# A change to a kernel

A Trainium2 kernel in raw Bass. Each change is traced through the code before it is run; then its result is given, and at the end why.

## The inputs

From the reference program:

~~~python
kernel_name = 'mk_vit_tower_d1_tok_img256_r4_f01844'
~~~

The reference program's inputs, by name, type and shape:

~~~text
x: float32 [128, 64, 64, 3]
L0_tok_fc0_w: float32 [3, 32]
L0_tok_fc0_b: float32 [32]
L0_tok_ln0_g: float32 [32]
L0_tok_ln0_b: float32 [32]
L0_tok_w1r: float32 [4, 32, 32, 12, 12]
L0_tok_w1i: float32 [4, 32, 32, 12, 12]
L0_tok_w2r: float32 [4, 32, 32, 12, 12]
L0_tok_w2i: float32 [4, 32, 32, 12, 12]
L0_tok_conv_w: float32 [4, 32, 32]
L0_tok_conv_b: float32 [4, 32]
L0_tok_ln_g: float32 [4, 32]
L0_tok_ln_b: float32 [4, 32]
L0_tok_fc1_w: float32 [32, 128]
L0_tok_fc1_b: float32 [128]
L0_tok_fc2_w: float32 [128, 64]
L0_tok_fc2_b: float32 [64]
L0_tok_fc3_w: float32 [64, 1]
L0_tok_fc3_b: float32 [1]
L0_attn_Wq: float32 [64, 64]
L0_attn_bq: float32 [64]
L0_attn_Wk: float32 [64, 64]
L0_attn_bk: float32 [64]
L0_attn_Wv: float32 [64, 64]
L0_attn_bv: float32 [64]
L0_attn_Wo: float32 [64, 64]
L0_attn_bo: float32 [64]
L0_ffn_gamma: float32 [64]
L0_ffn_beta: float32 [64]
L0_ffn_Wr: float32 [64, 8]
L0_ffn_br: float32 [8]
L0_ffn_W1: float32 [8, 64, 128]
L0_ffn_b1: float32 [8, 128]
L0_ffn_W2: float32 [8, 128, 64]
L0_ffn_b2: float32 [8, 64]
~~~

## The kernel

This version passes the check below. Parts that the changes do not touch are left out, as marked.

~~~python
import concourse.bass as bass
from concourse import mybir
from contextlib import ExitStack
B, HH, WW, CH, LAYERS, M = 128, 64, 64, 32, 4, 12
QUADS = B // 4
KX = M + 1
MODES = KX * M
COMP = 4
EPS = 1e-5
F1, F2 = 128, 64
OCH = 4
ROUNDS = 2 * (CH // OCH)
# ... lines 13 to 19 stand in the diff
STORED = ("stem", "layer")
MIXED = ("layer", "head")
def vit_tower(nc, x, p, cst, out, scratch):
    f32, i32, f32r = mybir.dt.float32, mybir.dt.int32, mybir.dt.float32r
    ALU, ACT, AX = mybir.AluOpType, mybir.ActivationFunctionType, mybir.AxisListType
    xmodes, ymodes, hstore, tok, fc0_rows = scratch
    ctx = ExitStack()
    with ctx:
        def sb(name, shape, dt=f32):
            return ctx.enter_context(nc.sbuf_tensor(name, shape, dt))
        def sem(name):
            return ctx.enter_context(nc.semaphore(name))
        wslot = sb("wslot", [128, MODES, COMP, CH])
        big = sb("big", [128, B * MODES])
        taken = [0]
        def carve(n):
            at = taken[0]
            taken[0] += n
            assert taken[0] <= B * MODES
            return big[:, at:at + n]
        h_in = [carve(2048) for _ in range(2)]
        h_new = [carve(2048) for _ in range(2)]
        y_sb = [carve(512) for _ in range(8)]
        y_sq = [carve(512) for _ in range(2)]
        h_px = [carve(512) for _ in range(4)]
        ss, rstd = (carve(128).rearrange("p (j n) -> p j n", j=2) for _ in range(2))
        var, nt = carve(64), carve(64)
        t_w = carve(2048).rearrange("p (j n) -> p j n", j=2)
        z_first = carve(1024)
        mix_sum = carve(24)
        gelu1 = [h_new[0][:, 512 * i:512 * i + 512] for i in range(4)]
        gelu2 = [h_new[1][:, 512 * i:512 * i + 512] for i in range(4)]
        tok_sb = t_w.rearrange("p j (i g b h) -> p j i g b h", i=2, g=2, b=4)
        with nc.sbuf_tensor("mix_room", [128, 5120], f32) as mix_room:
            pass
        z_hl = sb("z_hl", [128, 2, 2, 1024], f32r)
        x_hl = sb("x_hl", [128, 2, 512], f32r)
        xm = [mix_room[:, 0:32 * LOW_K * M].rearrange("p (i m) -> p i m", i=32),
              mix_room[:, 32 * LOW_K * M:32 * MODES].rearrange("p (i m) -> p i m", i=32)]
        y_st = sb("y_st", [128, 3 * COMP, 4, CH])
        y_kt = sb("y_kt", [128, 2, RUN])
        fw_sb = sb("fw_sb", [128, 2 * RUN])
        x_out = sb("x_out", [128, COMP, KX, M])
        z_kx = [z_first, sb("z_second", [128, 1024])[:, :]]
        w1_raw = sb("w1_raw", [128, OCH, M * M])
        w2_raw = sb("w2_raw", [128, OCH, M * M])
        xt = [t[:, :, :].rearrange("p o m -> p (o m)")[:, 0:512] for t in (w1_raw, w2_raw)]
        x_in = h_in[1][:, 0:384].rearrange("p (i w) -> p i w", i=2)
        x_cur = h_in[1][:, 384:776].rearrange("p (i g w) -> p i g w", i=2, g=4)
        x_tr = h_in[1][:, 776:1288]
        fc0_bd = h_in[1][:, 1288:1800]
        conv_w = h_in[0][0:32, 0:LAYERS * 32].rearrange("p (l c) -> p l c", l=LAYERS)
        fc0_c = h_in[0][0:4, 128:160]
        fc0_t = h_in[0][0:32, 160:164]
        c_center = h_in[0][0:32, 192:224]
        ident = sb("ident", [128, 128])
        c_fwh = sb("c_fwh", [128, 32])
        c_fww = sb("c_fww", [128, 32])
        c_inw = sb("c_inw", [128, 2, 2, 32])
        c_inh = sb("c_inh", [128, 64])
        c_sign = sb("c_sign", [128, 8])
        conv_bd = sb("conv_bd", [128, LAYERS, 128])
        conv_now = sb("conv_now", [128, 128])
        bias_row = sb("bias_row", [1, LAYERS * 32])
        bias_now = sb("bias_now", [1, 32])
        one_row = sb("one_row", [1, 32])
        g_all = sb("g_all", [128, 2, 5])
        g_now = sb("g_now", [128, 2])
        fc1_w = sb("fc1_w", [128, F1])
        fc1_b = sb("fc1_b", [128, 1])
        fc2_w = sb("fc2_w", [128, F2])
        fc2_b = sb("fc2_b", [128, 1])
        fc3_w = sb("fc3_w", [128, 32])
        fc3_b = sb("fc3_b", [128, 1])
        def bank(name, shape=[128, 512]):
            return ctx.enter_context(nc.psum_tensor(name, shape, f32))
        ps_y, ps_t1, ps_t2 = bank("ps_y", [128, 2, 512]), bank("ps_t1"), bank("ps_t2")
        ps_s, ps_f = bank("ps_s", [128, 2, 512]), bank("ps_f", [128, 2, 512])
        ps = [ps_y[:, 0, :], ps_y[:, 1, :], ps_t1[:, :], ps_t2[:, :]]
        s = {n: sem(n) for n in (
# ... lines 100 to 106 stand in the diff
        h_loaded = [s["h_loaded0"], s["h_loaded1"]]
        h_stored = [s["h_stored0"], s["h_stored1"]]
        tok_stored = [s["tok_stored0"], s["tok_stored1"]]
        x_half = [s["x_low"], s["x_high"]]
        x_first = [s["first_low"], s["first_high"]]
        primed = []
        def wait(eng, name, value):
            if isinstance(value, int) and value <= 0:
                return
            which = s[name] if isinstance(name, str) else name
            eng.wait_ge(which, value + sum(start for other, start in primed if other is which))
        def then(eng, name, value):
            wait(eng, name, value)
            if not isinstance(value, int):
                eng.nop(nofuse=True)
        def modes_wanted(half, seq, chunk, ph):
            return KX * (seq - 1) + (LOW_K if half == 0 else KX), 16 * (QUADS * ph + 8 * chunk + 8)
        def modes_part(half, chunk, c):
            m0, m1 = (0, LOW_K * M) if half == 0 else (LOW_K * M, MODES)
            src = xmodes[8 * chunk:8 * chunk + 8].rearrange("q (i c) (a m) -> a c (q i) m", i=4, a=COMP)
            dst = xm[half][32 * c:32 * c + 32, :, :]
            if c < 2:
                return [(dst, src[c][:, :, m0:m1])]
            return [(dst.rearrange("p (s i) m -> p i s m", i=2)[:, image],
                     src[c].rearrange("p (s i) m -> p i s m", i=2)[:, 1 - image, :, m0:m1]) for image in range(2)]
        def weight_views(slot, cols):
            dst = wslot[:, M:MODES, slot, cols].rearrange("p (k m) o -> p o k m", m=M)
            return dst, w2_raw[:, :, :].rearrange("p o (k m) -> p o k m", m=M)[:, :, ::-1, :]
        block = ctx.enter_context(nc.Block())
        LAST = QUADS * LAYERS
        def quads(eng, body, unroll=False):
            def rest(ph, kind, nxt):
                for base, slots in ((8, (0, 3)), (16, (1, 2))):
                    if unroll:
                        for q in range(base, base + 8):
                            body(QUADS * ph + q, q, kind, kind, kind, kind, ph, mixed=KX * 4 * ph, slots=slots)
                    else:
                        with eng.Fori(base, base + 8) as q:
                            body(QUADS * ph + q, q, kind, kind, kind, kind, ph, mixed=KX * 4 * ph, slots=slots)
                for q in range(24, 32):
                    chunk, part = (q - 24) // 4, q % 4
                    body(QUADS * ph + q, q, kind, kind, kind, nxt if q == 31 else kind, ph, part=part, chunk=chunk,
                         seq=4 * ph + chunk)
            def begin(ph, old, kind):
                for q in range(2):
                    body(QUADS * ph + q, q, kind, old if q == 0 else kind, old, kind, ph, part=q, chunk=2, seq=4 * ph - 2)
            def second(ph, kind):
# ... lines 154 to 163 left out
            with eng.Fori(1, LAYERS - 1) as ph:
                second(ph, "layer")
                rest(ph, "layer", "layer")
                begin(ph + 1, "layer", "layer")
            second(LAYERS - 1, "layer")
            rest(LAYERS - 1, "layer", "head")
            begin(LAYERS, "layer", "head")
            second(LAYERS, "head")
# ... lines 172 to 215 left out
        a = {n: sem("a_" + n) for n in (
            "const", "in", "h", "nrm", "nrmt", "nrmtc", "q", "k", "v", "qc", "kc", "vc", "s", "d2", "dist", "dm", "p", "pn", "pt",
            "ptc", "at", "atc", "o", "feat", "featt", "feattc", "logit", "ex", "exc", "w", "wt", "wtc", "up", "bc", "g", "gw",
            "down", "yc", "yt", "out", "stored", "step", "ones", "qb2",
# ... lines 220 to 242 left out
        def attention_sync(sp):
            def load(it):
                then(sp, a["h"], it)
# ... lines 246 to 249 left out
            def store(it):
                then(sp, a["out"], it + 1)
# ... lines 252 to 267 left out
        def attention_tensor(pe):
# ... lines 269 to 284 left out
            def experts(i, t0, t1):
                for t in range(t0, t1):
# ... lines 287 to 289 left out
                    if t % 2 == 0:
                        wait(pe, a["gw"], i * 2 * E + t - 1)
                        wait(pe, a["g"], i * 2 * E + t)
                        for half in range(2):
                            r = slice(D * half, D * half + D)
                            mm(ps[half][:, :], w1_pair[r, e // 2, :], feat_t[r, 512 * c:512 * c + 512], start=True, stop=True
# ... lines 296 to 310 left out
            def attention(it, both):
                bank_a, bank_b = ps_s[:, 0, :], ps_f[:, 0, :]
                pe.wait_ge(a["in"], 32 * it + 32)
                then(pe, a["w"], it)
# ... lines 315 to 326 left out
                then(pe, a["nrmtc"], it + 1)
# ... lines 328 to 335 left out
                then(pe, a["qc"], it + 1)
# ... lines 337 to 339 left out
                then(pe, a["kc"], it + 1)
# ... lines 341 to 355 left out
                then(pe, a["ptc"], it + 1)
# ... lines 357 to 438 left out
        def attention_vector(dve, newton):
# ... lines 440 to 446 left out
            def experts(i, t0, t1):
                for t in range(t0, t1):
# ... lines 449 to 451 left out
                    v_.tensor_tensor(hidw[t % 2], hid[t % 2], ps[2][:, :], ALU.mult).then_inc(a["gw"], 1)
# ... lines 453 to 458 left out
            def add_sum(i):
                wait(dve, a["yt"], i + 1)
                v_.tensor_tensor(o_tok, ps[2][:, :], o_tok, ALU.add).then_inc(a["out"], 1)
            def attention(it, both):
                c = [0]
                def link(ins):
                    c[0] += 1
                    ins.then_inc(a["step"], 1)
                    dve.wait_ge(a["step"], it * DVE_STEPS + c[0])
                def norm(dst, src, t):
                    link(v_.tensor_reduce(a_mean, groups(src), AX.X, ALU.add))
                    link(v_.tensor_scalar(a_mean, a_mean, 1.0 / D, None, ALU.mult))
# ... lines 471 to 473 left out
                    link(v_.tensor_tensor(sqr, cen, cen, ALU.mult))
                    link(v_.tensor_reduce(a_var, groups(sqr), AX.X, ALU.add))
                    if both and t is not None:
                        experts(it - 1, t + 1, t + 2)
                    v_.tensor_scalar(a_var, a_var, 1.0 / D, EPS, ALU.mult, ALU.add).then_inc(a["step"], 1)
                    newton(dve, a["step"], it * DVE_STEPS + c[0] + 1, a_rs, a_nt, a_var)
                    c[0] += 12
                    dve.wait_ge(a["step"], it * DVE_STEPS + c[0])
                    return v_.tensor_tensor(groups(dst), groups(cen), spread(a_rs), ALU.mult)
# ... lines 483 to 490 left out
                v_.tensor_tensor(groups(v_tok), groups(s_flat[0:D, :]), row(v_b, D, 2 * PAIRS), ALU.add).then_inc(a["vc"], 1)
# ... lines 492 to 499 left out
                link(v_.tensor_reduce(a_var, groups(prob), AX.X, ALU.add))
                link(v_.reciprocal(a_rs, a_var))
                v_.tensor_tensor(groups(pnorm), groups(prob), spread(a_rs), ALU.mult).then_inc(a["pn"], 1)
# ... lines 503 to 505 left out
                link(v_.tensor_tensor(h_res, ps_s[:, 0, :], h_tok, ALU.add))
                link(v_.tensor_tensor(groups(h_res), groups(h_res), row(o_b), ALU.add))
# ... lines 508 to 513 left out
                link(v_.tensor_tensor(groups(feat), groups(nrm2), row(gamma), ALU.mult))
                v_.tensor_tensor(groups(feat), groups(feat), row(beta), ALU.add).then_inc(a["feat"], 1)
# ... lines 516 to 518 left out
                link(v_.tensor_tensor(groups(logit, E), groups(ps_s[:, 0, 0:PAIRS * E], E), row(r_b), ALU.add))
# ... lines 520 to 524 left out
                link(v_.tensor_tensor(groups(ties, E * E), groups(ties, E * E), row(lower), ALU.mult))
                link(v_.tensor_tensor(beats, beats, ties, ALU.add))
                link(v_.tensor_reduce(wfull, four(beats), AX.X, ALU.add))
# ... lines 528 to 530 left out
                link(v_.scalar_tensor_tensor(wfull, wfull, 1.5, expw, ALU.is_lt, ALU.mult))
                link(v_.tensor_reduce(a_var, groups(wfull, E), AX.X, ALU.add))
                link(v_.reciprocal(a_rs, a_var))
                v_.tensor_tensor(groups(wfull, E), groups(wfull, E), spread(a_rs, E), ALU.mult).then_inc(a["w"], 1)
# ... lines 535 to 538 left out
            dve.wait_ge(s["y_done"], 8 * QUADS * (LAYERS + 1))
# ... lines 540 to 545 left out
            for half in range(2):
                last = v_.tensor_copy(w1_pair[D * half:D * half + D, :, :],
                                      e_w1.rearrange("p (e t) h -> p t e h", t=2)[:, half])
# ... lines 549 to 552 left out
        def _(sp):
# ... lines 554 to 561 left out
            for half in range(2):
                r = slice(64 * half, 64 * half + 64)
                plain.append((c_fwh[r, :], cst["fwd_h"][0:64, 0:32]))
                for wh in range(2):
                    plain.append((c_fww[64 * half + 32 * wh:64 * half + 32 * wh + 32, :], cst["fwd_w"][0:32, wh, 0:32]))
# ... lines 567 to 580 left out
            def load_x(n):
                then(sp, "x_ready", n)
# ... lines 583 to 595 left out
            def load_h(n, q, j, after):
                then(sp, h_stored[j], 16 * (n - QUADS + 1))
                then(sp, "y_done", after)
                sp.dma_start(h_in[j], hstore[bass.ds(q, 1), :, j, :].rearrange("a p n -> (a p) n")
                             ).then_inc(h_loaded[j], 16)
            def load_y(n, q, chunks):
                then(sp, "ymodes_stored", 256 * chunks)
                then(sp, "iw_done", 2 * (n - QUADS))
# ... lines 604 to 608 left out
            def store_h(n, q, j):
                then(sp, "act_done", 8 * n + 4 * j + 4)
                sp.dma_start(hstore[bass.ds(q, 1), :, j, :].rearrange("a p n -> (a p) n"), h_new[j]
                             ).then_inc(h_stored[j], 16)
            def store_modes(n, q):
                then(sp, "xout_done", n + 1)
                sp.dma_start(xmodes[bass.ds(q, 1)].rearrange("a p n -> (a p) n"),
                             x_out[:, :, :, :].rearrange("p a k m -> p (a k m)")).then_inc(s["xmodes_stored"], 16)
            def load_part(half, seq, chunk, ph):
                mixed, stored = modes_wanted(half, seq, chunk, ph)
                then(sp, "mix_done", mixed)
                then(sp, "xmodes_stored", stored)
                for c in range(COMP):
                    for dst, src in modes_part(half, chunk, c):
                        sp.dma_start(dst, src).then_inc(x_half[half], 16)
            def store_part(part, seq, chunk):
                k0, kn = PARTS[part]
                then(sp, "mix_read", KX * seq + k0 + kn)
# ... lines 627 to 632 left out
            def store_tok(n, q, j):
                then(sp, "tok_done", 4 * (n - LAST) + 2 * j + 2)
                for wh in range(2):
                    for pr in range(2):
                        r = 32 * (2 * wh + pr)
                        sp.dma_start(tok[bass.ds(4 * q + 2 * j, 2), 2 * pr:2 * pr + 2, 512 * wh:512 * wh + 512].rearrange("i r n -> r i n"),
                                     t_w[r:r + 2, j, :].rearrange("p (i n) -> p i n", i=2)).then_inc(tok_stored[j], 16)
            def body(n, q, front, back1, back2, nxt, ph, part=None, chunk=None, seq=None, mixed=0, slots=None):
                known = isinstance(q, int)
                q1, q2 = ((q - 1) % QUADS, (q - 2) % QUADS) if known else (q - 1, q - 2)
                source = ph if chunk in (0, 1) else ph - 1
                if front == "stem" and nxt == "stem":
                    load_x(n + 1)
                if front in MIXED:
                    load_h(n, q, 1, 8 * n)
                if back2 == "head":
                    store_tok(n - 2, q2, 1)
                if back1 in STORED:
                    store_h(n - 1, q1, 0)
                if nxt in MIXED:
                    if known and q == QUADS - 1:
                        load_y(n + 1, 0, 4 * ph + 1)
                        load_h(n + 1, 0, 0, 8 * n + 4)
                    else:
                        load_y(n + 1, q + 1, 4 * ph - 4 + (q + 1) // 8 + 1 if known else 4 * ph)
                        load_h(n + 1, q + 1, 0, 8 * n + 4)
                if back1 == "head":
                    store_tok(n - 1, q1, 0)
                if back1 in STORED:
                    store_h(n - 1, q1, 1)
                if back2 in STORED:
                    store_modes(n - 2, q2)
                if part is not None:
                    store_part(part, seq, chunk)
                    if part == 0 and chunk != 0:
                        load_part(1, seq, chunk, source)
                    if part == 2 and chunk != 3:
                        load_part(0, seq + 1, chunk + 1, source)
                if part == 3 and chunk == 3 and front == "head":
                    attention_load(sp)
            quads(sp, body)
            store_tok(LAST + QUADS - 1, QUADS - 1, 1)
            for j in range(2):
                wait(sp, tok_stored[j], 64 * QUADS)
            attention_sync(sp)
        @block.gpsimd
        def _(pool):
            for which, start in primed:
                pool.sem_inc(which, start)
            for t in (fc3_w[:, :], fc0_bd, conv_bd[:, :, :], y_kt[:, :, :]):
                nc.gpsimd.memset(t, 0.0)
            nc.gpsimd.memset(one_row[:, :], 1.0)
            nc.gpsimd.memset(x_cur, 1.0).then_inc(s["const_zero"], 1)
            pool.wait_ge(s["const_in"], consts[0])
            def load_raw(l, rnd, slots):
                parts = "riir" if slots[0] == 0 else "irri"
                o0, done = rnd * OCH % CH, l * ROUNDS + rnd
                then(pool, "w_added", 2 * done)
                for c, part in enumerate(parts):
                    rows = slice(32 * c, 32 * c + 32)
                    for dst, src in ((w1_raw, p[f"tok_w1{part}"]), (w2_raw, p[f"tok_w2{part}"])):
                        pool.dma_start(dst[rows, :, :].rearrange("p o m -> p (o m)"),
                                       src[bass.ds(l, 1), :, o0:o0 + OCH].rearrange("l i o k m -> (l i) (o k m)")
                                       ).then_inc(s["w_raw"], 16)
                if rnd == 0:
                    then(pool, "mix_done", KX * 4 * l)
                    nc.gpsimd.memset(wslot[:, M * M:MODES, :, :], 0.0).then_inc(s["w_zero"], 1)
            def add_weights(l, rnd, slot, second):
                o0, done = rnd * OCH % CH, l * ROUNDS + rnd
                then(pool, "w_scaled", 3 * done + 2 + second)
                view, rev = weight_views(slot, slice(o0, o0 + OCH))
                nc.gpsimd.tensor_tensor(view, view, rev, ALU.add).then_inc(s["w_added"], 1)
            def load_first(ph, half, c):
                mixed, stored = modes_wanted(half, 4 * ph, 0, ph)
                then(pool, "mix_done", mixed)
# ... lines 708 to 713 stand in the diff
                for sx in range(2):
                    src = fw_sb[:, RUN * sx:RUN * sx + RUN].rearrange("p (k r) -> p k r", r=32)[:, :, 0:2 * M]
                    last = nc.gpsimd.tensor_copy(x_out[:, 2 * sx:2 * sx + 2, :, :], src.rearrange("p k (a m) -> p a k m", a=2))
                last.then_inc(s["xout_done"], 1)
            def body(n, q, front, back1, back2, nxt, ph, part=None, chunk=None, seq=None, mixed=0, slots=None):
                if slots is not None:
# ... lines 720 to 730 stand in the diff
        def _(pe):
            mm = nc.tensor.matmul
            pe.wait_ge(s["const_in"], consts[0])
            pe.wait_ge(s["const_zero"], 1)
            mm(ps_t1[0:4, 0:32], fc0_t, c_center, start=True, stop=True).then_inc(s["fc0_center"], 1)
            mm(ps_y[:, 0, 0:1], fc1_w[0:32, :], g_all[0:32, 1, 4:5], start=True, stop=True).then_inc(s["fc1_shift"], 1)
            for g in range(4):
                for l in range(LAYERS):
                    last = mm(ps_t2[32 * g:32 * g + 32, 32 * l:32 * l + 32], conv_w[:, l, :], c_center, start=True, stop=True)
            last.then_inc(s["conv_center"], 1)
            pe.wait_ge(s["fc0_placed"], 16 * 64)
            pe.wait_ge(s["conv_placed"], 1)
            pe.wait_ge(s["pads_zero"], 1)
            def turn_x(n):
                pe.wait_ge(s["x_ready"], n + 1)
                wait(pe, "x_copied", n)
                wait(pe, "fw_read", n - 2)
                for k in range(4):
                    for wh in range(2):
                        for i in range(2):
                            at, image = 128 * k + 64 * i, i ^ (k % 2)
                            last = mm(ps_s[64 * wh:64 * wh + 49, 0, at:at + 64], x_cur[:, k // 2, 2 * wh + k % 2, :],
                                      ident[:, 64 * image:64 * image + 64], start=True, stop=True)
                last.then_inc(s["x_turned"], 1)
            def lift(n, k):
                pair = 4 * n + k
                pe.wait_ge(s["x_copied"], n + 1)
                wait(pe, "y_read", 2 * pair)
                for wh in range(2):
                    r = slice(64 * wh, 64 * wh + 49)
                    mm(ps_y[:, wh, :], x_tr[r, 128 * k:128 * k + 128], fc0_bd[r, :], start=True, stop=True).then_inc(s["y_done"], 1)
            def inv_w(n, j, fw_count, tw_count, to):
                i = n - QUADS
                wait(pe, "y_loaded", 64 * i + 64)
                wait(pe, "iw_read", 2 * i + j)
                wait(pe, "fw_read", fw_count)
                wait(pe, "tw_done", tw_count)
                for sx in range(2):
                    r = slice(64 * sx, 64 * sx + 64)
                    last = mm(to[:, sx, 0:RUN], c_inw[r, :, :, :].rearrange("p i h w -> p (i h w)"), y_kt[r, j, :],
                              start=True, stop=True)
                last.then_inc(s["iw_done"], 1)
            def inv_h(n, k, both):
                j, i, odds = k // 2, n - QUADS, (0, 1) if both else (k % 2,)
                if k % 2 == 0:
                    wait(pe, "iw_read", 2 * i + j + 1)
                    wait(pe, h_loaded[j], 16 * i + 16)
                wait(pe, "y_read", 2 * (4 * n + k))
                for odd in odds:
                    for image in range(2):
                        for wh in range(2):
                            r, half = slice(64 * image + 32 * wh, 64 * image + 32 * wh + 32), image ^ odd
                            mm(y_of(odd, both)[64 * half:64 * half + 64, wh, :].rearrange("p (w o) -> p o w", o=32), c_inh[r, :],
                               z_kx[j][r, :].rearrange("p (o w) -> p o w", w=32)[:, :, 16 * odd:16 * odd + 16],
                               start=True, stop=False)
            def conv(k, wh, both):
# ... lines 787 to 790 left out
                last.then_inc(s["y_done"], 1)
            def turn_out(unit, kind, k, wh, tok_before):
                wait(pe, "xhat_done", unit + 1)
                wait(pe, "act_done", unit if kind in STORED else 8 * LAST)
# ... lines 795 to 799 left out
                last.then_inc(s["t1_done"], 1)
            def turn_back(unit, k, wh):
                wait(pe, "act_done", unit + 1)
# ... lines 803 to 806 left out
                last.then_inc(s["t2_done"], 1)
            def fwd_h(m, j, to, mixed, iw_count, fw_count, y_count):
                then(pe, "px_done", 8 * m + 4 * j + 4)
                then(pe, "tw_done", 2 * m + j)
                then(pe, "mix_read", mixed)
                then(pe, "iw_read", iw_count)
                then(pe, "fw_read", fw_count)
                then(pe, "y_read", y_count)
                for odd in range(2):
                    for wh in range(2):
                        for image in range(2):
                            half, at = image ^ odd, 64 * image + 32 * wh
                            r = slice(64 * half, 64 * half + 64)
                            last = mm(to[at:at + 32, odd, :], c_fwh[r, :], h_px[2 * odd + wh][r, :], start=True, stop=True)
                last.then_inc(s["f_done"], 1)
            def fwd_w(m, iw_count, g1_count):
                then(pe, "tw_done", 2 * m + 2)
                then(pe, "g1_done", g1_count)
                then(pe, "iw_read", iw_count)
                then(pe, "fw_read", m)
# ... lines 827 to 834 left out
            def mix(part, chunk, seq, ph, k, count, tw_count, to, free):
# ... lines 836 to 845 left out
                wait(pe, "y_read" if to is ps_y else "g1_done", free)
                wait(pe, "mix_read", KX * seq + k0 + k)
                for b in range(count):
                    kx = k0 + k + b
                    half = 0 if kx < LOW_K else 1
                    for g in range(3):
                        for t in range(4):
                            mode = kx * M + 4 * g + t
                            y = to[32 * t:32 * t + 32, b, 0:3 * COMP * CH].rearrange("p (a g o) -> p g a o", a=COMP, g=3)
                            last = mm(y[:, g], xm[half][:, :, mode - half * LOW_K * M],
# ... lines 856 to 890 left out
            def body(n, q, front, back1, back2, nxt, ph, part=None, chunk=None, seq=None, mixed=0, slots=None):
# ... lines 892 to 999 left out
        def _(act):
# ... lines 1001 to 1010 left out
            def square(unit, wh, of):
                act.wait_ge(s["y_done"], unit + 1)
                wait(act, "ss_done", unit - 1)
                af(y_sq[wh], of[:, wh, :], ACT.Square).then_inc(s["sq_done"], 1)
            def keep_y(unit, k, wh, of):
                wait(act, "t1_done", unit - 7)
                af(y_sb[2 * k + wh], of[:, wh, :], ACT.Copy).then_inc(s["y_read"], 1)
            def px(unit, k, wh, half):
                act.wait_ge(s["t2_done"], unit + 1)
                wait(act, "f_done", half)
                af(h_px[2 * (k % 2) + wh], ps_t2[:, :], ACT.Copy).then_inc(s["px_done"], 1)
            def gelu(unit, m, k, wh, kind):
                act.wait_ge(s["t1_done"], unit + 1)
# ... lines 1024 to 1026 left out
                af(h_new[k // 2][:, at:at + 512], ps_t1[:, :], ACT.Identity if kind == "stem" else ACT.Gelu,
                   bias=g_now[:, 1:2], scale=g_now[:, 0:1]).then_inc(s["act_done"], 1)
            def g1(v, half):
                act.wait_ge(s["fc1_done"], 2 * v + half + 1)
                wait(act, "fc2_done", 2 * v + half - 1)
                src = (ps_s if half else ps_f)[:, :, :].rearrange("p a n -> p (a n)")
                af(h_new[0][:, 1024 * half:1024 * half + 1024], src, ACT.Gelu, bias=fc1_b[:, :]).then_inc(s["g1_done"], 1)
# ... lines 1034 to 1037 left out
            def sign_w1(l, rnd, o, slots):
# ... lines 1039 to 1041 left out
                for slot in slots:
# ... lines 1043 to 1045 left out
            def sign_w2(l, rnd, slot, second):
                if second:
                    wait(act, "w_added", 2 * (l * ROUNDS + rnd) + 1)
                af(w2_raw[:, :, :], w2_raw[:, :, :], ACT.Copy, scale=c_sign[:, 4 + slot:5 + slot]).then_inc(s["w_scaled"], 1)
            def body(n, q, front, back1, back2, nxt, ph, part=None, chunk=None, seq=None, mixed=0, slots=None):
                starts = isinstance(q, int) and q == 0
                if starts and front in MIXED:
                    act.wait_ge(s["y_done"], 8 * n)
                    af(conv_now[:, :], conv_bd[:, bass.ds(ph - 1, 1), :].rearrange("p l o -> p (l o)"), ACT.Copy
                       ).then_inc(s["conv_ready"], 1)
                if part == 0 and chunk == 0:
                    wait(act, "mix_done", KX * seq)
                    af(bias_now[:, :], bias_row[:, bass.ds(32 * ph, 32)], ACT.Copy, scale=float(HH * WW)).then_inc(s["bias_ready"], 1)
                for k in range(4):
# ... lines 1060 to 1063 left out
                    if k == 3 and starts and front in STORED:
                        wait(act, "act_done", 8 * n)
                        af(g_now[:, :], g_all[:, :, bass.ds(ph, 1)].rearrange("p a l -> p (a l)"), ACT.Copy).then_inc(s["g_ready"], 1)
                        act.wait_ge(s["g_ready"], ph + 1)
                    if back1 == "head":
                        pair = 4 * (n - 1 - LAST) + k
                        v, opening = 2 * pair, isinstance(pair, int) and pair == 0
                        if opening:
                            for j in range(2):
                                act.wait_ge(h_stored[j], 16 * LAST)
                            act.wait_ge(s["t2_done"], 8 * LAST)
# ... lines 1075 to 1090 left out
                    if front in MIXED and back1 in STORED:
# ... lines 1092 to 1095 left out
                        if slots is not None and k == 3:
                            sign_w2(ph, q - 8, slots[1], 1)
# ... lines 1098 to 1104 left out
                        if slots is not None and k == 1:
                            sign_w1(ph, q - 8, bass.ds(4 * q - 8 * 4 if slots[0] == 0 else 4 * q - 16 * 4, OCH), slots)
                            sign_w2(ph, q - 8, slots[0], 0)
                        continue
                    for wh in range(2):
# ... lines 1110 to 1113 left out
                        if slots is not None and k == 3 and wh == 0 and front in STORED:
                            sign_w2(ph, q - 8, slots[1], 1)
# ... lines 1116 to 1118 left out
                    if slots is not None and k == 1 and front in STORED:
                        sign_w1(ph, q - 8, bass.ds(4 * q - 8 * 4 if slots[0] == 0 else 4 * q - 16 * 4, OCH), slots)
                        sign_w2(ph, q - 8, slots[0], 0)
            take_x(0)
            quads(act, body)
            g2(8 * QUADS - 1, 4 * QUADS - 1, 1, 1)
            attention_scalar(act)
        @block.vector
        def _(dve):
            v_ = nc.vector
            dve.wait_ge(s["const_in"], consts[0])
            v_.memset(ps_s[:, :, :], 0.0).then_inc(s["pads_zero"], 1)
            dve.wait_ge(s["fc0_center"], 1)
            v_.tensor_copy(fc0_c, ps_t1[0:4, 0:32]).then_inc(s["fc0_copied"], 1)
            dve.wait_ge(s["fc1_shift"], 1)
            v_.tensor_tensor(fc1_b[:, :], fc1_b[:, :], ps_y[:, 0, 0:1], ALU.add)
            v_.tensor_scalar(fc1_w[:, :], fc1_w[:, :], g_all[:, 0, 4:5], None, ALU.mult)
            dve.wait_ge(s["conv_center"], 1)
            dve.wait_ge(s["const_zero"], 1)
            for g in range(4):
                r = slice(32 * g, 32 * g + 32)
                last = v_.tensor_copy(conv_bd[r, :, 32 * g:32 * g + 32], ps_t2[r, 0:128].rearrange("p (l o) -> p l o", l=LAYERS))
            last.then_inc(s["conv_placed"], 1)
            def flat(t):
                return t[:, :, :].rearrange("p a n -> p (a n)")
            def groups(t):
                return t.rearrange("p (a c) -> p a c", c=32)
            def copy_x(n):
                dve.wait_ge(s["x_turned"], n + 1)
                wait(dve, "y_done", 8 * n)
                v_.tensor_copy(x_tr[0:113, :], ps_s[0:113, 0, :]).then_inc(s["x_copied"], 1)
            def turn_z(n, j, of):
                i = n - QUADS
                wait(dve, "iw_done", 2 * i + j + 1)
                dve.wait_ge(s["y_done"], 8 * (n - 1) + 4 * j + 4)
                v_.transpose(z_kx[j].rearrange("p (o w) -> p o w", w=32), flat(of).rearrange("p (k o) -> p o k", o=32)
                             ).then_inc(s["iw_read"], 1)
            def turn_w(m, j, of):
                wait(dve, "f_done", 2 * m + j + 1)
                wait(dve, "fw_done", m)
                v_.transpose(t_w[:, j, :].rearrange("p (c k) -> p c k", k=32), flat(of).rearrange("p (w c) -> p c w", c=32)
                             ).then_inc(s["tw_done"], 1)
            def turn_modes(m):
                wait(dve, "fw_done", m + 1)
                wait(dve, "xout_done", m)
# ... lines 1164 to 1170 stand in the diff
                                 ).then_inc(s["xhat_done"], 1)
            def sums(unit, k, wh):
# ... lines 1173 to 1198 stand in the diff
                    at = KX * seq + k0 + k + b
                    dve.wait_ge(s["mix_done"], at + 1)
                    if k + b == 0:
                        wait(dve, "ymodes_stored", 64 * (4 * seq + part))
                    total = mix_sum[:, 12 * b:12 * b + 12]
                    y = groups(of[:, b, 0:3 * COMP * CH])
                    v_.tensor_reduce(total, y, AX.X, ALU.add).then_inc(s["mix_sum"], 1)
                    dve.wait_ge(s["mix_sum"], at + 1)
                    v_.scalar_tensor_tensor(y_st[:, :, k + b, :], total.unsqueeze(2).to_broadcast([128, 3 * COMP, CH]), -1.0 / CH, y, ALU.mult, ALU.add).then_inc(s["mix_read"], 1)
            def take_xt(unit, wh):
                v = unit - 8 * LAST
                dve.wait_ge(s["t1_done"], unit + 1)
                wait(dve, "fc1_done", 2 * v - 2)
                v_.tensor_copy(xt[wh], ps_t1[:, :]).then_inc(s["xt_done"], 1)
            def take_tok(pair, k, m):
                dve.wait_ge(s["fc3_done"], pair + 1)
                if k % 2 == 0:
                    wait(dve, tok_stored[k // 2], 64 * (m - LAST))
                    wait(dve, "fw_done", LAST)
                dst = tok_sb[:, k // 2, :, k % 2, :, :]
                if k % 2:
                    dst = dst[:, ::-1, :, :]
                v_.tensor_scalar(dst.rearrange("p i b h -> p b i h"), ps_t1[:, :].rearrange("p (b i h) -> p b i h", b=4, i=2),
                                 fc3_b[:, :], None, ALU.add).then_inc(s["tok_done"], 1)
            def body(n, q, front, back1, back2, nxt, ph, part=None, chunk=None, seq=None, mixed=0, slots=None):
                for k in range(4):
                    unit = 2 * (4 * n + k)
                    turned, kind = unit - 6, front if k == 3 else back1
                    fresh, (m, kn) = front if k >= 2 else back1, (n, k - 2) if k >= 2 else (n - 1, k + 2)
                    inner = back1 == "head"
                    visit = (part, seq, k - 1, 2 if k == 1 else PARTS[part][1] - 2) if part is not None and k % 2 == 1 else None
                    both = front in MIXED and not inner
                    if visit is not None and front == "stem":
                        mix(*visit, ps_f)
                    if inner:
                        head_slot(n, k, unit, turned, front, back2, kind, nxt, fresh, m, kn, visit)
                        continue
                    if not both:
                        if k == 0 and back2 in STORED:
                            turn_w(n - 2, 1, ps_f)
                        if k == 2 and back2 in STORED:
                            turn_modes(n - 2)
                        if k == 2 and back1 in STORED:
                            turn_w(n - 1, 0, ps_f)
                        if k == 3 and nxt in MIXED:
                            turn_z(n + 1, 0, ps_s)
                    for wh in range(2):
                        if kind == "head":
                            take_xt(turned + wh, wh)
                        if fresh is not None:
                            normed(2 * (4 * m + kn) + wh, 2 * m + kn // 2, kn, wh)
                        if wh == 0 and k == 3 and front == "stem" and nxt == "stem":
                            copy_x(n + 1)
                    if both:
                        if k == 0:
                            turn_w(n - 2, 1, ps_s)
                        if k == 1:
                            turn_z(n, 1, ps_s)
                        if k == 2:
                            turn_w(n - 1, 0, ps_s)
                        if k == 3 and nxt in MIXED:
                            turn_z(n + 1, 0, ps_s)
                        if visit is not None:
                            mix(*visit, ps_y)
                    if front is not None:
                        sums(unit, k, 0)
# ... lines 1265 to 1272 stand in the diff
                if k == 0 and back2 in STORED:
                    turn_w(n - 2, 1, ps_f)
                if k == 1 and back2 in STORED:
                    turn_modes(n - 2)
                if not opening:
                    take_xt(turned - 1, 1)
                    if fresh is not None or k == 2:
                        late = 2 * (4 * n + k - 3)
                        normed(late + 1, 2 * n - 2 + (k + 1) // 2, (k + 1) % 4, 1)
                if visit is not None:
                    mix(*visit, ps_f)
                if k == 0 and front in MIXED:
                    turn_z(n, 1, ps_f)
                if k == 2 and nxt in MIXED:
# ... lines 1287 to 1296 stand in the diff
                    take_xt(turned, 0)
                if fresh is not None:
                    normed(2 * (4 * m + kn), 2 * m + kn // 2, kn, 0)
                if front is not None:
                    sums(unit + 1, k, 1)
            def newton(eng, step, at, r, t, v):
                eng.wait_ge(step, at)
                v_.tensor_scalar(t.bitcast(i32), v.bitcast(i32), 1, None, ALU.logical_shift_right).then_inc(step, 1)
                eng.wait_ge(step, at + 1)
                v_.tensor_scalar(r.bitcast(i32), t.bitcast(i32), -1, 0x5F3759DF, ALU.mult, ALU.add).then_inc(step, 1)
                for i in range(3):
                    eng.wait_ge(step, at + 2 + 3 * i)
                    v_.tensor_tensor(t, r, r, ALU.mult).then_inc(step, 1)
                    eng.wait_ge(step, at + 3 + 3 * i)
                    v_.scalar_tensor_tensor(t, t, -0.5, v, ALU.mult, ALU.mult).then_inc(step, 1)
                    eng.wait_ge(step, at + 4 + 3 * i)
                    v_.scalar_tensor_tensor(r, t, 1.5, r, ALU.add, ALU.mult).then_inc(step, 1)
            copy_x(0)
            quads(dve, body)
            take_tok(4 * QUADS - 1, 3, LAST + QUADS - 1)
            attention_vector(dve, newton)
def transform_tables():
    import numpy as np
    k, ky, h = np.arange(KX), np.arange(M), np.arange(HH)
    ch, sh = np.cos(2 * np.pi * np.outer(h, k) / HH), np.sin(2 * np.pi * np.outer(h, k) / HH)
    fwd_h, inv_h = np.zeros((2, HH, 2, 32)), np.zeros((4, 32, 2, HH))
    for i in range(2):
        fwd_h[i, :, i, 0:KX], fwd_h[i, :, i, 16:16 + KX] = ch, sh
    for i in range(4):
        inv_h[i, 0:KX, i % 2, :], inv_h[i, 16:16 + KX, i % 2, :] = ch.T, sh.T
    fwd_w, inv_w = np.zeros((4, 32, 2, 4, 32)), np.zeros((4, 32, 2, 4, 32))
    scale = np.where(ky == 0, 1.0, 2.0) / (HH * WW)
    for j in range(2):
        r = np.arange(32)
        w = 16 * (r % 4) + 8 * j + r // 4
        cw, sw = np.cos(2 * np.pi * np.outer(w, ky) / WW), np.sin(2 * np.pi * np.outer(w, ky) / WW)
        for i in range(4):
            fwd_w[i, :, j, i, 0:M], fwd_w[i, :, j, i, M:2 * M] = cw, sw
            inv_w[i, 0:M, j, i, :], inv_w[i, M:2 * M, j, i, :] = (cw * scale).T, (sw * scale).T
    center = np.zeros((4, 32, 4, 32))
    for i in range(4):
        center[i, :, i, :] = np.eye(32) - 1.0 / 32
    s1 = np.array([[1, -1, -1, -1], [1, 1, 1, -1], [1, 1, 1, -1], [-1, 1, 1, 1]])
    s2 = np.array([[1, -1, 1, 1], [1, 1, -1, 1], [-1, -1, 1, -1], [1, -1, 1, 1]])
    s2[:, 3], s2[:, 2] = s2[:, 3] * s2[:, 0], s2[:, 2] * s2[:, 1]
    sign = np.repeat(np.concatenate([s1, s2], 1), 32, 0)
# ... lines 1343 to 1377 left out
~~~

## The check

Each version is built for the chip and then run in the instruction-level simulator with its race detector on. The run must end, and the outputs must be finite and agree with the reference within bounds. A version can fail by a data race, a semaphore race, a deadlock, NaN or inf, wrong values, a read of memory that it has not written, or a refusal by the build. The simulator fills memory that was never written with NaN and refuses most reads of bytes that still belong to an earlier tile. The race detector takes semaphore waits and drains, with what follows from them, as order. Queue order serves between TensorE's matmuls and transposes, except in the row-tile case below; on another engine it does not order a compute instruction's write after an earlier compute instruction's read, whatever the distance. It also counts as data races, when nothing orders them, two engines on one PSUM bank and 32-partition quadrant, reads included; two matmuls from different row tiles of one tiling mode into one bank and quadrant; and two Pool instructions in which different Q7 cores both read or both write the same 16 partitions, the cores being counted from each operand's start partition. A wait on an engine's compute instruction covers its earlier compute instructions. Most reads of SBUF or PSUM bytes last written under another tensor's name are refused, padding included.

## Change 1, to the kernel above

~~~diff
--- before.py
+++ after.py
@@ -13,7 +13,6 @@
 PARTS = ((0, 4), (4, 3), (7, 3), (10, 3))
 LOW_K = 7
 RUN = KX * CH
-NEWTON = 9
 D, E, H = 64, 8, 128
 PAIRS = 8
 STEPS = B // 2 // PAIRS
@@ -100,7 +99,7 @@
             "const_in", "const_zero", "fc0_center", "fc0_copied", "fc0_stored", "fc0_placed", "conv_center", "conv_placed",
             "pads_zero", "fc1_shift", "x_loaded", "x_ready", "x_turned", "x_copied", "conv_ready", "g_ready", "bias_ready",
             "h_loaded0", "h_loaded1", "h_stored0", "h_stored1", "y_loaded", "xmodes_stored", "ymodes_stored",
-            "y_done", "sq_done", "y_read", "ss_done", "norm_step", "xhat_done", "t1_done", "act_done", "t2_done",
+            "y_done", "sq_done", "y_read", "ss_done", "var_done", "norm_step", "xhat_done", "t1_done", "act_done", "t2_done",
             "px_done", "f_done", "tw_done", "fw_done", "fw_read", "xout_done", "iw_done", "iw_read",
             "x_low", "x_high", "first_low", "first_high", "mix_done", "mix_sum", "mix_read", "w_raw", "w_zero", "w_scaled", "w_added",
             "xt_done", "fc1_done", "g1_done", "fc2_done", "g2_done", "fc3_done", "tok_done", "tok_stored0", "tok_stored1")}
@@ -708,6 +707,11 @@
                 then(pool, "xmodes_stored", stored)
                 for dst, src in modes_part(half, 0, c):
                     pool.dma_start(dst, src).then_inc(x_first[half], 16)
+            def rsqrt_half(n, j):
+                then(pool, "ss_done", 8 * n + 4 * j + 4)
+                nc.gpsimd.tensor_scalar(var[:, :], ss[:, j, :], 1.0 / CH, EPS, ALU.mult, ALU.add).then_inc(s["var_done"], 1)
+                then(pool, "var_done", 2 * n + j + 1)
+                nc.gpsimd.tensor_scalar(rstd[:, j, :], var[:, :], -0.5, None, ALU.pow).then_inc(s["norm_step"], 1)
             def order_x(m):
                 wait(pool, "xmodes_stored", 16 * m)
                 then(pool, "fw_read", m + 1)
@@ -720,11 +724,16 @@
                     load_raw(ph, q - 8, slots)
                     if q >= 16:
                         load_first(ph, (q - 16) // 4, q % 4)
+                if front is not None:
+                    rsqrt_half(n, 0)
                 if back2 in STORED:
                     order_x(n - 2)
                 if slots is not None:
-                    for second in range(2):
-                        add_weights(ph, q - 8, slots[second], second)
+                    add_weights(ph, q - 8, slots[0], 0)
+                if front is not None:
+                    rsqrt_half(n, 1)
+                if slots is not None:
+                    add_weights(ph, q - 8, slots[1], 1)
             quads(pool, body, unroll=True)
             attention_pool(pool)
         @block.tensor
@@ -1164,7 +1173,7 @@
                 v_.transpose(fw_sb[:, :], ps_s[:, :, 0:RUN]).then_inc(s["fw_read"], 1)
             def normed(unit, half, k, wh):
                 dve.wait_ge(s["y_read"], unit + 1)
-                dve.wait_ge(s["norm_step"], NEWTON * (half + 1))
+                dve.wait_ge(s["norm_step"], half + 1)
                 at = 16 * (2 * (k % 2) + wh)
                 v_.tensor_tensor(groups(y_sb[2 * k + wh]), groups(y_sb[2 * k + wh]),
                                  rstd[:, k // 2, at:at + 16].unsqueeze(2).to_broadcast([128, 16, 32]), ALU.mult
@@ -1173,26 +1182,6 @@
                 dve.wait_ge(s["sq_done"], unit + 1)
                 at = 16 * (2 * (k % 2) + wh)
                 v_.tensor_reduce(ss[:, k // 2, at:at + 16], groups(y_sq[wh]), AX.X, ALU.add).then_inc(s["ss_done"], 1)
-            def rsqrt_half(n, j):
-                step, at, r, t, v = s["norm_step"], NEWTON * (2 * n + j), rstd[:, j, :], nt[:, :], var[:, :]
-                dve.wait_ge(s["ss_done"], 8 * n + 4 * j + 4)
-                v_.tensor_scalar(v, ss[:, j, :], 64.0 / 9.0 / CH, 64.0 / 9.0 * EPS, ALU.mult, ALU.add).then_inc(step, 1)
-                dve.wait_ge(step, at + 1)
-                v_.tensor_scalar(r.bitcast(i32), v.bitcast(i32), -0.5, float(0x5F3759DF), ALU.mult, ALU.add).then_inc(step, 1)
-                dve.wait_ge(step, at + 2)
-                v_.tensor_tensor(t, r, r, ALU.mult).then_inc(step, 1)
-                dve.wait_ge(step, at + 3)
-                v_.tensor_tensor(t, t, v, ALU.mult).then_inc(step, 1)
-                dve.wait_ge(step, at + 4)
-                v_.scalar_tensor_tensor(t, t, -10.0 / 3.0, t, ALU.add, ALU.mult).then_inc(step, 1)
-                dve.wait_ge(step, at + 5)
-                v_.scalar_tensor_tensor(r, t, 5.0, r, ALU.add, ALU.mult).then_inc(step, 1)
-                dve.wait_ge(step, at + 6)
-                v_.tensor_tensor(t, r, r, ALU.mult).then_inc(step, 1)
-                dve.wait_ge(step, at + 7)
-                v_.scalar_tensor_tensor(t, t, -4.5 / 64.0, v, ALU.mult, ALU.mult).then_inc(step, 1)
-                dve.wait_ge(step, at + 8)
-                v_.scalar_tensor_tensor(r, t, 1.5, r, ALU.add, ALU.mult).then_inc(step, 1)
             def mix(part, seq, k, count, of):
                 k0 = PARTS[part][0]
                 for b in range(count):
@@ -1265,8 +1254,6 @@
                         if k == 1 and both:
                             turn_modes(n - 2)
                         sums(unit + 1, k, 1)
-                    if k % 2 and front is not None:
-                        rsqrt_half(n, k // 2)
             def head_slot(n, k, unit, turned, front, back2, kind, nxt, fresh, m, kn, visit):
                 pair = 4 * (n - 1 - LAST) + k
                 opening = isinstance(pair, int) and pair == 0
@@ -1287,10 +1274,6 @@
                     turn_z(n + 1, 0, ps_f)
                 if not opening:
                     take_tok(pair - 1, (k - 1) % 4, n - 1 if k else n - 2)
-                    if k == 0:
-                        rsqrt_half(n - 1, 1)
-                    if k == 2 and front is not None:
-                        rsqrt_half(n, 0)
                 if front is not None:
                     sums(unit, k, 0)
                 if kind is not None:
~~~

### Trace

1. Hunks in order.
 - `NEWTON = 9` goes.
 - Semaphore `var_done` is added.
 - Pool gains `rsqrt_half(n, j)`: it reads `ss[:, j, :]`, writes and reads `var`, writes `rstd[:, j, :]`, and increments `var_done` and `norm_step`.
 - Pool's `body` now runs rsqrt half 0, `order_x`, first `add_weights`, rsqrt half 1, second `add_weights`.
 - `normed` waits for `half + 1` instead of `NEWTON * (half + 1)`.
 - The Vector `rsqrt_half` and its three call sites go.

2. Values. The old chain used v = (64/9)(ss/CH + EPS), a cubic step ending in `t + 5.0`, then a Newton step with `-4.5 / 64.0`. At convergence t = r²v = 1, so (1 − 10/3) + 5 = 8/3, and 8/3 · rsqrt(64/9 · x) = rsqrt(x). The new code forms `ss/CH + EPS` and raises it to −0.5, which is the same quantity. The base is at least 1e-5 for a sum of squares, so no NaN arises.

3. Operands. `ss`, `var` and `rstd` are slices of the SBUF tensor `big`, so Pool's lack of PSUM access does not matter. Shapes are [128, 64] on both sides: `rearrange("p (j n)", j=2)` of 128 leaves 64, and `var` is `carve(64)`. Is `ALU.pow` legal on Pool? The Trainium skill does not say. Nothing printed refuses it, and the operands are plain fp32, so only a small doubt stays.

4. First write before read. `sums` writes `at = 16 * (2 * (k % 2) + wh)`, giving columns 0, 16, 32, 48, each 16 wide, for k = 0, 1. All 64 columns of half 0 exist when `ss_done` reaches 4. At n = 0, j = 1 the wait is 8, which covers k = 2, 3. Pool then reads only written bytes.

5. Counts. Each half gives one `norm_step`: half index 2n + j raises it to 2n + j + 1. `normed` passes `2 * m + kn // 2` and waits one more: for m = 0, kn = 0 it waits 1; for n = 40, half 1, it waits 82. `var_done` after half 2n + j is 2n + j + 1, the value waited on. Each has only Pool as incrementer, so no foreign increment can meet the wait.

6. Does `pow` read `var` before the first instruction has finished? `then(pool, "var_done", 2 * n + j + 1)` stands between them. The skill's GPSIMD page warns that consecutive Pool instructions are no barrier; this semaphore wait is the remedy it asks for, and both instructions start at partition 0 with 128 partitions.

7. Does the next half overwrite `var` while the previous `pow` still reads it? Pool queue order does not serve here. Half (n,1) waits `ss_done` 8n + 8, reached by `sums` at k = 3 of body n. Before that, Vector ran `normed` at k = 2 (m = n, kn = 0), which waited `norm_step` 2n + 1. Half (n+1,0) waits 8n + 12, after Vector's k = 0 `normed` of (n,1), which waited 2n + 2. In `head_slot`, `normed(2 * (4 * m + kn), ...)` at k = 2 precedes the `sums` of k = 3, and at k = 0 it precedes the `sums` of k = 1. The order is transitive in both forms.

8. Does Vector overwrite `ss[:, j]` while Pool reads it? `sums` of (n+1,0) starts at body n+1, k = 0; (n,0) was read before `norm_step` 2n + 1, waited on in body n, k = 2. For half 1, `sums` at body n+1, k = 2 follows `normed` of (n,1) at k = 0. In head bodies the k = 0 `normed` again stands before the k = 2 `sums`.

9. Does Pool overwrite `rstd[:, j]` while an old `normed` reads it? In normal bodies (n−1,0) is read at k = 2, 3 of body n−1, and (n−1,1) at k = 0, 1 of body n. In head bodies the late call `normed(late + 1, ...)` pushes (n−1,0), kn = 1, wh = 1 into body n, k = 0, and (n−1,1), kn = 3 into k = 2. The new write of half 0 waits for `sums(unit + 1, 1)` of body n and that of half 1 for `sums(unit + 1, 3)`. Both follow those reads on Vector, and a wait on an engine's compute instruction covers its earlier compute instructions.

10. Removed waits. The old Vector `rsqrt_half` waited on Vector's own `ss_done` and steps. Between its old place and the next `norm_step` wait stand `turn_w`, `turn_modes` and `take_xt`, in head bodies also `sums`, and in the opening one `turn_z` too. `turn_w` has `fw_done`, `turn_modes` has `xout_done`, and `take_xt` has `fc1_done`. `mix_sum` reuse is closed by `wait(pe, "mix_read", KX * seq + k0 + k)` ahead of the `mix_done` that Vector waits for. None leaned on the removed lines.

11. Deadlock through `order_x`. Pool now holds half (n,1) behind `order_x(n - 2)`, which waits `fw_read` n − 1 and `xmodes_stored` 16(n − 2). The first comes from `turn_modes(n - 2)` at body n: k = 1 when `both` and in head bodies, k = 2 before `normed` in the stem. All precede the need for half (n,1) in body n+1, and half (n,0) was served before `order_x`. The second is SP's store of n − 3 in body n − 1, resting on older norms.

12. Deadlock through the weights. With slots, round d: ACT at k = 1 runs `sign_w1` and the first `sign_w2`, meeting `w_scaled` 3d + 2. Pool's first `add_weights` follows, then half (n,1). ACT's second `sign_w2` at k = 3 waits `w_added` 2d + 1, which Pool gives before half (n,1); so the k = 3 squares can run, `ss_done` reaches 8n + 8, and the second add waits 3d + 3. Had both adds stood before half 1, the ring would only be slower. At body q = 8, `load_raw` waits `mix_done` KX·4·l: mixing of the prior layer uses bodies q ≤ 7. `load_first` at q = 16 waits `xmodes_stored` for eight quads, stored by body q = 9. No cycle forms.

13. Phase ends. `front is not None` yields two halves per quad, the last being n = LAST + QUADS − 1. The old head code delayed half 1 into the next body's k = 0; the new Pool code runs it in its own body, before `normed` in that next body. The opening body's skipped call belonged to a half computed in the preceding normal body. The counts stay even. Some of `quads`'s `second` is left out, but all engines share that schedule.

14. Weighing. The riskiest new access is Pool's rewrite of `var` for the next half; it is closed by `then(pool, "ss_done", 8 * n + 4 * j + 4)` together with Vector's earlier `dve.wait_ge(s["norm_step"], half + 1)`. The residual doubt is whether the builder takes `pow` on Pool. The forecast is that the version passes.

Verdict before the run: it passes the check (chance of passing: 88 in 100).

### Result

The version was refused by the build.

~~~text
AssertionError: tensor_scalar on nc.gpsimd: op0=pow and op1=bypass must each be one of bypass, add, subtract, mult, max, min, is_equal, is_gt, is_ge, is_le, is_lt, the Pool engine's TENSOR_SCALAR op set (neuron-cc: NCC_IXCG966 "Instruction engine check failed (Pool)"; a bit-vector op pair is a Vector-engine-only form there, NCC_IBIR766). not_equal and the bit-vector ops run on nc.vector.tensor_scalar; divide, pow, mod and abs_max on neither engine's tensor_scalar
  line 737, in _: quads(pool, body, unroll=True)
  line 156, in quads: body(0, 0, "stem", None, None, "stem", 0)
  line 728, in body: rsqrt_half(n, 0)
  line 714, in rsqrt_half: nc.gpsimd.tensor_scalar(rstd[:, j, :], var[:, :], -0.5, None, ALU.pow).then_inc(s["norm_step"], 1)
~~~

## Trying a fix

The build refuses `nc.gpsimd.tensor_scalar(rstd[:, j, :], var[:, :], -0.5, None, ALU.pow)`: its op0 is `pow`, and the printed Pool set holds only bypass, add, subtract, mult, max, min and comparisons. The stack reaches it in the first body, `rsqrt_half(n, 0)`; the change's `pow` line set it off. Vector is no refuge, since its `tensor_scalar` refuses `pow` too. A repair can form the root on Pool with mult and add alone. The old chain does so, except for `scalar_tensor_tensor`, which no printed Pool code uses. Completing the square avoids it: t² − (10/3)t + 5 = (t − 5/3)² + 20/9. Twelve instructions result, eleven on `var_done`, so half 2n + j starts at 11(2n + j); the last alone raises `norm_step`, and `normed` keeps `half + 1`.

~~~diff
--- before.py
+++ after.py
@@ -710,7 +710,22 @@
             def rsqrt_half(n, j):
                 then(pool, "ss_done", 8 * n + 4 * j + 4)
-                nc.gpsimd.tensor_scalar(var[:, :], ss[:, j, :], 1.0 / CH, EPS, ALU.mult, ALU.add).then_inc(s["var_done"], 1)
-                then(pool, "var_done", 2 * n + j + 1)
-                nc.gpsimd.tensor_scalar(rstd[:, j, :], var[:, :], -0.5, None, ALU.pow).then_inc(s["norm_step"], 1)
+                g_, at, r, t, v = nc.gpsimd, 11 * (2 * n + j), rstd[:, j, :], nt[:, :], var[:, :]
+                c = [0]
+                def link(ins):
+                    c[0] += 1
+                    ins.then_inc(s["var_done"], 1)
+                    then(pool, "var_done", at + c[0])
+                link(g_.tensor_scalar(v, ss[:, j, :], 64.0 / 9.0 / CH, 64.0 / 9.0 * EPS, ALU.mult, ALU.add))
+                link(g_.tensor_scalar(r.bitcast(i32), v.bitcast(i32), -0.5, float(0x5F3759DF), ALU.mult, ALU.add))
+                link(g_.tensor_tensor(t, r, r, ALU.mult))
+                link(g_.tensor_tensor(t, t, v, ALU.mult))
+                link(g_.tensor_scalar(t, t, -5.0 / 3.0, None, ALU.add))
+                link(g_.tensor_tensor(t, t, t, ALU.mult))
+                link(g_.tensor_scalar(t, t, 20.0 / 9.0, None, ALU.add))
+                link(g_.tensor_tensor(r, t, r, ALU.mult))
+                link(g_.tensor_tensor(t, r, r, ALU.mult))
+                link(g_.tensor_tensor(t, t, v, ALU.mult))
+                link(g_.tensor_scalar(t, t, -4.5 / 64.0, 1.5, ALU.mult, ALU.add))
+                g_.tensor_tensor(r, t, r, ALU.mult).then_inc(s["norm_step"], 1)
             def order_x(m):
                 wait(pool, "xmodes_stored", 16 * m)
~~~

Every scalar operation is now mult or add, and each dependent step waits for the one before. `nt` is carved already, so no space is added. The last read of `nt` is ordered before the next half by `normed` and `ss_done`, as steps 7 and 9 argue for `var` and `rstd`. The new risks are the int32 seed on Pool, which must compute in fp32 as on Vector, and the many unrolled waits. A pass is more likely than not. Chance of passing: 77 in 100.

The patched version passed the check.

The run bears out the diagnosis: with mult and add alone on Pool, the build accepts the version and the values agree within bounds, the int32 seed included (simulator only; not run on a chip). This cures the refusal for the check and keeps the inverse root on Pool with `half + 1`. It gives up the two-instruction form: each half is a chain of twelve. No other printed Pool line uses `pow`.

## Why change 1 failed

The deciding rule comes from the message: both ops of `tensor_scalar` on Pool must belong to that instruction's own set; the message names the ops and gives no dtype, memory or wait that would lift the rule. The second op, left out, counts as the permitted bypass, so `ALU.pow` alone breaks it. Before the change, the Vector chain built the root from mult and add, and no printed line asked either engine for a power.

On a chip. The build refuses this version, so no program exists and nothing reaches a chip.

The trace in hindsight. Step 3 reached the right place and asked "Is `ALU.pow` legal on Pool?", then closed with "Nothing printed refuses it, and the operands are plain fp32". That treated the absence of a printed rule as permission; dtype and memory say nothing about the op set.

The printed code gave a warning. `ALU.pow` appears nowhere in the printed parts of the kernel before the change: the removed `rsqrt_half` spent nine Vector instructions on the inverse root, and attention's `newton` builds it from a shift, multiplies and adds. That hints at a restriction without proving it.

Step 14 still named `pow` as the residual doubt, yet it forecast a pass, and that forecast is false. The counts of step 5 recheck: half index 2n + j is 81 for n = 40, j = 1, so `normed` waits for 82. The order argued in steps 7 and 9 also has to hold for `nt` in the patched version, and that version passed.

To carry over. When a change puts arithmetic on Pool's `tensor_scalar`, check op0 and op1 against that instruction's own op set, even where the kernel already uses the op on Vector. Where an op is missing from the set, leave it on an engine that takes it, as Vector takes the bit-vector ops; where neither engine's `tensor_scalar` takes it, as with pow, the value can be built from listed ops with a wait or an explicit drain between dependent steps.
